# A change to a kernel

A Trainium2 kernel in raw Bass for eight cores. Each change is traced through the code before it is run; then its result is given, and at the end why.

## The inputs

The reference program's inputs, by name, type and shape, before any split over the cores:

~~~text
x: float32 [5120, 64]
adj: float32 [5120, 5120]
L0_gnn_W_u: float32 [64, 64]
L0_gnn_diag_u: float32 [2048]
L0_gnn_par_u: float32 [2]
L0_gnn_W_i: float32 [64, 64]
L0_gnn_diag_i: float32 [3072]
L0_gnn_par_i: float32 [2]
L0_gnn_ln_gamma: float32 [64]
L0_gnn_ln_beta: float32 [64]
L1_gnn_W: float32 [64, 64]
L1_gnn_Theta: float32 [64, 64]
L1_gnn_Wq: float32 [64, 64]
L1_gnn_bq: float32 [64]
L1_gnn_Wv: float32 [64, 64]
L1_gnn_bv: float32 [64]
~~~

## The kernel

This version passes the check below. Parts that the changes do not touch are left out, as marked.

~~~python
import math
import numpy as np
import concourse.bass as bass
import concourse.mybir as mybir
FP32 = mybir.dt.float32
FP32R = mybir.dt.float32r
INT32 = mybir.dt.int32
ALU = mybir.AluOpType
ACT = mybir.ActivationFunctionType
AX = mybir.AxisListType
P = 128
N = 5120
D = 64
# ... lines 14 to 20 left out
OWN = N // CORES
OB = OWN // P
OUB = NU // CORES // P
PANELS = (1024, 1024, 1024, 1024, 512, 256, 256)
PANEL_AT = tuple(sum(PANELS[:n]) for n in range(len(PANELS)))
CHUNK = (512, 512, 512, 512, 512, 256, 256)
CHUNKS_OF = tuple(cols // chunk for cols, chunk in zip(PANELS, CHUNK))
# ... lines 28 to 30 left out
TILE = OB * max(PANELS)
PARTS = CORES
PART = OB
SMALL = 4 * D + NB + 4
def units():
    out = [(0, 0, 2), (0, 2, 3)] + [(0, first, OB) for first in range(OB, NB, OB)]
    for panel in range(1, LATE):
        out += [(panel, first, OB) for first in range(0, NB, OB)]
    out += [(LATE, 0, OB), (LATE, OB, OB)] + [(panel, 0, OB) for panel in range(LATE + 1, len(PANELS))]
    out += [(LATE, first, OB) for first in range(2 * OB, NB, OB)]
    for panel in range(LATE + 1, len(PANELS)):
        out += [(panel, first, OB) for first in range(OB, NB - OB, OB)]
        out += [(panel, NB - OB, OB)] if panel < len(PANELS) - 1 else [(panel, NB - OB, 3), (panel, NB - 2, 2)]
    return out
def places():
    out, fill, at, nth, ends = [], 0, 0, 0, [0]
    for u, (panel, _, n) in enumerate(UNITS):
        size = n * PANELS[panel]
# ... lines 49 to 64 left out
PANEL_END = [max(u for u, unit in enumerate(UNITS) if unit[0] == panel) + 1 for panel in range(len(PANELS))]
EDGE_AT = [(panel, OB) for panel in range(1, len(PANELS))]
ROWS_AT = {(panel, (2 + j) * OB): (2 * j, 2) for panel in range(1, len(PANELS)) for j in range(PANELS[panel - 1] // P // 2)}
TOP_AT = (LATE, 5 * OB)
GATHER_AT, NEAR = UNITS.index((len(PANELS) - 2, 6 * OB, OB)), 3
COPY_ROWS_AT, FOLD_AT = (len(PANELS) - 1, 2 * OB), (len(PANELS) - 1, 4 * OB)
# ... lines 71 to 80 left out
LN_EPS = 1e-5
# ... lines 82 to 84 left out
LOWEST = -3.0e38
NO_EDGE_BELOW = 0.99 * math.log(N * min(THRESHOLDS)) / 2
# ... lines 87 to 90 left out
    def __init__(self, eng, sem, n=0):
        self.eng, self.sem, self.n = eng, sem, n
# ... lines 93 to 96 left out
def newton(nc, link, y, v, tmp):
    link(nc.vector.tensor_tensor(tmp, y, y, ALU.mult))
    link(nc.vector.scalar_tensor_tensor(tmp, tmp, -0.5, v, ALU.mult, ALU.mult))
    link(nc.vector.scalar_tensor_tensor(y, tmp, 1.5, y, ALU.add, ALU.mult))
def inv_sqrt(nc, link, out, v, sd, tmp):
    link(nc.vector.reciprocal(out, sd))
    newton(nc, link, out, v, tmp)
# ... lines 104 to 112 left out
    def new(self, name, shape, dt=FP32):
        size = 4
        for n in shape[1:]:
            size *= n
        return self.at(name, self.take(size), shape, dt)
class Kernel:
    def __init__(self, nc, ins, out):
# ... lines 120 to 161 left out
        self.gamma = m.at("gamma", o + 5376, [P, D])
# ... lines 163 to 169 left out
        self.own_out = m.at("own_rows_out", region[0], [P, OB, D])
# ... lines 171 to 181 left out
        self.squares = m.new("squares", [P, 2, NB])
        self.ssq_xw, self.sq_n = self.squares[:, 0, :], self.squares[:, 1, :]
# ... lines 184 to 208 left out
        self.ps = nc.alloc_psum_tensor("ps", [P, 8 * BANK], FP32)
    def sem(self, name):
        assert name not in self.sems, name
        self.sems[name] = self.spare.pop(0) if self.spare else self.nc.alloc_semaphore(name)
        return self.sems[name]
# ... lines 214 to 231 left out
    def bank(self, b, cols=BANK, first=0, rows=slice(0, P)):
        return self.ps[rows, b * BANK + first:b * BANK + first + cols]
# ... lines 234 to 305 left out
def by_blocks(k, tag, wide, tall, scale=None):
# ... lines 307 to 309 left out
    with nc.Block() as block:
# ... lines 311 to 324 left out
        def _(dve):
            for b in range(NQ // 2):
                dve.wait_ge(turned, b + 1)
                for h in range(2):
                    src = k.bank(6 + b % 2).rearrange("p (m h d) -> p m h d", h=2, d=D)[:, :, h, :]
                    if scale is None:
                        done = nc.vector.tensor_copy(tall_v[:, b, h], src)
                    else:
                        s = scale[:].rearrange("p (q h m) -> p q h m", h=2, m=PER)[:, b, h]
# ... lines 334 to 337 left out
def embed_and_columns(k):
# ... lines 339 to 356 left out
        link = Chain(pool, pool_own)
# ... lines 358 to 363 left out
    def root(act, part):
        act.wait_ge(ln_var, part + 1)
        nc.scalar.activation(k.rows2[:, blocks(part)], k.rows[:, blocks(part)], ACT.Sqrt).then_inc(ln_sd, 1)
# ... lines 367 to 390 left out
    def vector(dve):
        link = Chain(dve, own)
        def norm(part):
# ... lines 394 to 398 left out
            link(nc.vector.reduce_sum(rows3, x, AX.X))
# ... lines 400 to 402 left out
            link(nc.vector.reduce_sum(rows, sq, AX.X))
            nc.vector.tensor_scalar(rows, rows, 1.0 / D, LN_EPS, ALU.mult, ALU.add).then_inc(ln_var, 1)
# ... lines 405 to 409 left out
        def embed(part):
# ... lines 411 to 414 left out
            nc.vector.tensor_tensor(k.emb[:, b, :], k.emb[:, b, :], k.h[:, b, :], ALU.add).then_inc(e_ready, 1)
# ... lines 416 to 428 left out
        link(nc.vector.tensor_tensor(k.x1[:], k.xin[:], k.beta[:].unsqueeze(1).to_broadcast(whole), ALU.add))
        link(nc.vector.tensor_tensor(k.x1[:], k.x1[:], k.h[:], ALU.add))
# ... lines 431 to 456 left out
def network_and_features(k):
# ... lines 458 to 461 left out
    h2_done, h2_copied = k.sem("h2_done"), k.sem("h2_copied")
    back, back_read = k.sem("h2_back"), k.sem("h2_back_read")
    var, root, own = k.sem("pair_var"), k.sem("pair_root"), k.sem("pair_own")
# ... lines 465 to 477 left out
        earlier = [e for e in order[:order.index(event)] if bank_of[e] == bank_of[event] and (before or isinstance(e, int))]
# ... lines 479 to 483 left out
    with nc.Block() as block:
        @block.sync
        def _(sp):
            sp.wait_ge(zeroed, 3)
            for dst, src in ((k.gamma[:], i["ln_gamma"].partition_broadcast(P)),
# ... lines 489 to 509 left out
        def _(act):
            def step(p, r, turn):
# ... lines 512 to 516 left out
                for g in range(TGS):
                    if before and g == 1:
                        act.wait_ge(h2_done, p)
# ... lines 520 to 523 left out
                    if before and g in ROOTS_AT:
                        act.wait_ge(var, 2 * (p - 1) + ROOTS_AT.index(g) + 1)
                        nc.scalar.activation(k.pair[1][:], k.pair[0][:], ACT.Sqrt).then_inc(root, 1)
# ... lines 527 to 529 left out
                    if before and g == V_AT + 2:
                        act.wait_ge(v_ready, p)
                        for j in range(2):
                            b = NB - 2 - 2 * (p - 1) + j
                            nc.scalar.activation(k.xw_sq[:, 0:D], k.vw[:, j, D:2 * D], ACT.Square,
                                                 accum_out=k.ssq_xw[:, b:b + 1]).then_inc(xw_own, 1)
                            act.wait_ge(xw_own, 4 * (p - 1) + 2 * j + 1)
                            nc.scalar.activation(k.xw_sq[:, 0:D], k.ln_out[:, j, :], ACT.Square,
                                                 accum_out=k.sq_n[:, b:b + 1]).then_inc(xw_own, 1)
                            act.wait_ge(xw_own, 4 * (p - 1) + 2 * j + 2)
                    if before and g == Q_AT + 1:
                        act.wait_ge(q_done, p)
                        nc.scalar.activation(k.stat_op[:, (NB - 2 * p) * P:(NB - 2 * p + 2) * P], k.bank(Q_BANK, 2 * P), ACT.Identity,
                                             bias=k.b_q8[:], scale=1.0).then_inc(q_hi, 1)
# ... lines 544 to 546 left out
        def _(dve):
# ... lines 548 to 553 left out
            def norm(t, which):
# ... lines 555 to 558 left out
                nc.vector.tensor_scalar(k.pair[0][:], k.mv[:, :, 1:2], LN_EPS, None, ALU.add).then_inc(var, 1)
# ... lines 560 to 563 left out
            def step(t, r, turn):
# ... lines 565 to 571 left out
                link(nc.vector.tensor_tensor(k.ln_out[:], k.ln_out[:], k.gamma[:].unsqueeze(1).to_broadcast(two), ALU.mult))
                link(nc.vector.tensor_tensor(k.ln_in[:], k.ln_out[:], pair_of(k.x1, t), ALU.add))
# ... lines 574 to 580 left out
                nc.vector.tensor_tensor(k.vw[:], k.bank(V_BANK, 4 * D).rearrange("p (j c) -> p j c", j=2),
                                        k.b_vw[:].unsqueeze(1).to_broadcast([P, 2, 2 * D]), ALU.add).then_inc(v_ready, 1)
# ... lines 583 to 585 left out
                nc.vector.scalar_tensor_tensor(op, k.bank(Q_BANK, 2 * P, rows=low), k.b_q8[low, :], op.bitcast(FP32),
                                               ALU.add, ALU.subtract).then_inc(q_lo, 1)
# ... lines 588 to 590 left out
        def _(pe):
# ... lines 592 to 594 left out
            def step(p, r, turn):
# ... lines 596 to 623 left out
                def product(q, g):
# ... lines 625 to 631 left out
                    if g == TGS - 1:
                        done.then_inc(h2_done, 1)
# ... lines 634 to 687 left out
def features_operand(k, tag):
# ... lines 689 to 695 left out
    with nc.Block() as block:
        @block.scalar
        def _(act):
            act.wait_ge(own, 1)
            nc.scalar.activation(k.inv_norms[:], k.squares[:], ACT.Sqrt).then_inc(root, 1)
# ... lines 701 to 709 left out
        def _(dve):
            link = Chain(dve, own)
            link(nc.vector.tensor_scalar(k.squares[:], k.squares[:], NORM_MIN, None, ALU.max))
            dve.wait_ge(root, 1)
            inv_sqrt(nc, link, k.inv_norms[:], k.squares[:], k.inv_norms[:], k.norms[:])
            link(nc.vector.tensor_tensor(k.norms[:], k.inv_norms[:], k.squares[:], ALU.mult))
# ... lines 716 to 718 left out
            link(nc.vector.reciprocal(k.inv_norm[:], k.rows3[:]))
# ... lines 720 to 735 left out
def softmax_pass(k, tag, first_slot, loaded, ready):
# ... lines 737 to 746 left out
    with nc.Block() as block:
# ... lines 748 to 788 left out
        def _(act):
            def step(s, r, turn):
                act.wait_ge(neg_max, s + 1)
                w = rows_of(r)
                nc.scalar.activation(w[:], w[:], ACT.Exp, bias=k.nmax[r % 2][:],
                                     accum_out=k.z[:, s:s + 1]).then_inc(exp_done, 1)
# ... lines 795 to 797 left out
        def _(dve):
            nc.vector.memset(k.bank(4, 3 * BANK), 0.0).then_inc(zeroed, 1)
            def inverse(s, r):
                at_least(dve, summed, s - LAG)
                at_least(dve, exp_done, s)
                nc.vector.reciprocal(k.rz_blk[(r - 1) % 2][:], k.z[:, s - 1:s]).then_inc(rz_ready, 1)
            def step(s, r, turn):
# ... lines 805 to 809 left out
                for ch, (start, width, _) in enumerate(chunks):
                    cols = slice(start, start + width)
                    at_least(dve, scored, NCH * s + ch + 1)
                    nc.vector.tensor_tensor_reduce(out=rows[:, cols], in0=scores(k, chunks, bufs, r, ch), in1=rows[:, cols],
                                                   scale=1.0, scalar=LOWEST, op0=ALU.mult, op1=ALU.max,
                                                   accum_out=k.mx[:, ch:ch + 1]).then_inc(masked, 1)
# ... lines 816 to 818 left out
                nc.vector.tensor_reduce(k.nmax[r % 2][:], k.mx[:, 0:NCH], AX.X, ALU.max, negate=True).then_inc(neg_max, 1)
# ... lines 820 to 823 left out
class Across:
# ... lines 825 to 831 left out
        nc.tensor.transpose(k.bank(self.banks[0], P, rows=slice(0, 1)), column[:], k.ident[:]).then_inc(self.row, 1)
# ... lines 833 to 835 left out
    def vector(self, dve, out, sign=1.0):
        k, nc = self.k, self.k.nc
        dve.wait_ge(self.row, 1)
        nc.vector.tensor_reduce(k.row1[0:1, 0:1], k.bank(self.banks[0], P, rows=slice(0, 1)), AX.X, self.op)\
# ... lines 840 to 843 left out
def component_mask(k, tag, layer):
# ... lines 845 to 847 left out
    total = Across(k, f"{tag}_total", ALU.add, (3, 7))
# ... lines 849 to 851 left out
    with nc.Block() as block:
        @block.scalar
        def _(act):
# ... lines 855 to 859 left out
            nc.scalar.activation(k.rows3[:], k.rows[:], ACT.Exp, bias=k.one[1][:], accum_out=k.one[0][:]).then_inc(total.column, 1)
# ... lines 861 to 881 left out
        def _(dve):
# ... lines 883 to 890 left out
            link(nc.vector.tensor_tensor(k.rows[:], k.rows[:], k.structural[:], ALU.add))
            nc.vector.reduce_max(k.one[0][:], k.rows[:], AX.X).then_inc(top.column, 1)
            top.vector(dve, k.one[1], -1.0)
            total.vector(dve, k.one[2])
            link(nc.vector.reciprocal(k.one[3][:], k.one[2][:]))
# ... lines 896 to 915 left out
def prune_pass(k, tag, threshold):
# ... lines 917 to 922 left out
    with nc.Block() as block:
# ... lines 924 to 962 left out
        def _(act):
            def step(s, r, turn):
                act.wait_ge(neg_max, s + 1)
                w = k.work[r % 2]
                nc.scalar.activation(w[:], w[:], ACT.Exp, bias=k.nmax[r % 2][:],
                                     accum_out=k.z[:, s:s + 1]).then_inc(exp_done, 1)
# ... lines 969 to 971 left out
        def _(dve):
            def finish(s, r):
                w, inverse = k.work[(r - 1) % 2], k.rz_blk[(r - 1) % 2]
                at_least(dve, exp_done, s)
                nc.vector.reciprocal(inverse[:], k.z[:, s - 1:s]).then_inc(own, 1)
# ... lines 977 to 979 left out
                nc.vector.scalar_tensor_tensor(w[:], w[:], k.comp_mask[:, s - 1:s], k.ring[(r - 1) % RING_B][:],
                                               ALU.mult, ALU.mult, accum_out=k.conn[:, s - 1:s]).then_inc(pruned, 1)
            def step(s, r, turn):
# ... lines 983 to 987 left out
                for ch, (start, width, _) in enumerate(CHUNKS):
                    cols = slice(start, start + width)
                    at_least(dve, scored, NCH * s + ch + 1)
                    nc.vector.tensor_tensor_reduce(out=k.work[r % 2][:, cols], in0=scores(k, CHUNKS, bufs, r, ch),
                                                   in1=k.ring[r][:, cols], scale=1.0, scalar=LOWEST, op0=ALU.mult,
                                                   op1=ALU.max, accum_out=k.mx[:, ch:ch + 1]).then_inc(masked, 1)
                dve.wait_ge(masked, NCH * (s + 1))
                nc.vector.tensor_reduce(k.nmax[r % 2][:], k.mx[:], AX.X, ALU.max, negate=True).then_inc(neg_max, 1)
# ... lines 996 to 1000 left out
def queries(k, tag):
# ... lines 1002 to 1010 left out
    with nc.Block() as block:
        @block.scalar
        def _(act):
            for g in range(groups):
# ... lines 1015 to 1018 left out
                for j in range(2):
                    nc.scalar.activation(q_columns(g, j), q_bank(j), ACT.Identity, bias=k.b_q8[:], scale=1.0).then_inc(q_hi, 1)
# ... lines 1021 to 1035 left out
        def _(dve):
            low = slice(D, P)
            for g in range(groups):
                for j in range(2):
                    dve.wait_ge(q_hi, 2 * g + j + 1)
                    nc.vector.scalar_tensor_tensor(q_columns(g, j, low), q_bank(j, low), k.b_q8[low, :],
                                                   q_columns(g, j, low).bitcast(FP32), ALU.add, ALU.subtract)\
                      .then_inc(q_lo, 1)
def rows_times(k, tag, src, weights, bank, cols, consume, before=None, scalar_before=None):
# ... lines 1045 to 1084 left out
def values(k, tag):
# ... lines 1086 to 1097 left out
    def consume(dve, g, view):
        link, b = state["link"], slice(g * PER, (g + 1) * PER)
        link(nc.vector.tensor_tensor(k.tall[:, b, :], view[:, :, 0:D], k.g_b[:].unsqueeze(1).to_broadcast([P, PER, D]),
                                     ALU.add))
        link(nc.vector.tensor_copy(k.g_xw[:], view[:, :, D:2 * D]))
        link(nc.vector.tensor_tensor(k.g_xw[:], k.g_xw[:], k.g_xw[:], ALU.mult))
        link(nc.vector.reduce_sum(k.ssq_xw[:, b], k.g_xw[:], AX.X))
        link(nc.vector.tensor_tensor(k.g_xw[:], k.n1[:, b, :], k.n1[:, b, :], ALU.mult))
        link(nc.vector.reduce_sum(k.sq_n[:, b], k.g_xw[:], AX.X))
        return nc.vector.tensor_copy(k.one[0][:], k.ones[:])
    rows_times(k, tag, k.n1, k.g_w[:], 2, 2 * D, consume, before)
def node_operand(k, tag, layer):
    nc, i = k.nc, k.i
    weights, own = k.sem(f"{tag}_weights"), k.sem(f"{tag}_own")
    var, root = k.sem(f"{tag}_degrees"), k.sem(f"{tag}_roots")
    top = Across(k, f"{tag}_max", ALU.max, (4, 5))
    total = Across(k, f"{tag}_total", ALU.add, (6, 7))
    with nc.Block() as block:
# ... lines 1116 to 1124 left out
        def _(act):
            act.wait_ge(top.out, 1)
            nc.scalar.activation(k.rows3[:], k.rows[:], ACT.Exp, bias=k.one[1][:], accum_out=k.one[0][:])\
              .then_inc(total.column, 1)
            act.wait_ge(var, 1)
            nc.scalar.activation(k.structural[:], k.z[:], ACT.Sqrt).then_inc(root, 1)
        @block.vector
        def _(dve):
            link = Chain(dve, own)
            link(nc.vector.tensor_tensor(k.rows[:], k.conn[:], k.feat_mag[:], ALU.mult))
            nc.vector.reduce_max(k.one[0][:], k.rows[:], AX.X).then_inc(top.column, 1)
            top.vector(dve, k.one[1], -1.0)
            link(nc.vector.tensor_scalar(k.z[:], k.conn[:], EPS, None, ALU.max))
            nc.vector.tensor_copy(k.mx[:, 0:1], k.z[:, 0:1]).then_inc(var, 1)
# ... lines 1139 to 1141 left out
            link(nc.vector.reciprocal(k.one[3][:], k.one[2][:]))
# ... lines 1143 to 1152 left out
def edge_degrees(k, tag):
    nc = k.nc
    out, moved, turned, own = k.sem(f"{tag}_out"), k.sem(f"{tag}_moved"), k.sem(f"{tag}_turned"), k.sem(f"{tag}_own")
    with nc.Block() as block:
# ... lines 1157 to 1174 left out
        def _(dve):
# ... lines 1176 to 1178 left out
            link(nc.vector.reciprocal(k.rz[:], k.rows[:]))
# ... lines 1180 to 1183 left out
    with nc.Block() as block:
        @block.sync
        def _(sp):
            load_ring(k, sp, k.hp_v, loaded, used, RING_B, True, True)
        @block.scalar
        def _(act):
            def step(s, r, turn):
                for q in range(NQ):
                    act.wait_ge(turned, NQ * s + q + 1)
                    nc.scalar.activation(k.adj_t[q % 4][:], k.bank(q % 4), ACT.Copy).then_inc(copied, 1)
            for s in range(NB):
                step(s, s % RING_B, s // RING_B)
        @block.vector
        def _(dve):
            def step(s, r, turn):
                at_least(dve, used, s + 1)
                b = NB - 1 - s
                nc.vector.tensor_copy(k.g_dv[:], k.structural[:, b:b + 1]).then_inc(read, 1)
                at_least(dve, read, 2 * s + 1)
                nc.vector.tensor_scalar(k.msg[:, b, :], k.bank(6 + r % 2, D), k.g_dv[:], None, ALU.mult)\
                  .then_inc(read, 1)
                dve.wait_ge(read, 2 * s + 2)
            for s in range(NB):
                step(s, s % RING_B, s // RING_B)
        @block.tensor
        def _(pe):
            def step(s, r, turn):
                wait_loaded(pe, loaded, r, turn, True)
                rows = k.ring[slot_of(r, RING_B, True)]
                at_least(pe, read, 2 * s - 2)
                for q in range(NQ + 2):
                    if q < NQ:
                        at_least(pe, copied, NQ * s + q - 3)
                        for m in range(PER):
                            c = q * BANK + m * P
                            done = nc.tensor.transpose(k.bank(q % 4, P, m * P), rows[:, c:c + P], k.ident[:])
                        done.then_inc(turned, 1)
                    if q >= 2:
                        f = q - 2
                        pe.wait_ge(copied, NQ * s + f + 1)
                        for m in range(PER):
                            done = nc.tensor.matmul(k.bank(6 + r % 2, D), k.adj_t[f % 4][:, m * P:(m + 1) * P],
                                                    k.tall[:, f * PER + m, :], start=f == 0 and m == 0,
                                                    stop=f == NQ - 1 and m == PER - 1)
                done.then_inc(used, 1)
            for s in range(NB):
                step(s, s % RING_B, s // RING_B)
def remaining_edges(k, tag, layer):
    nc = k.nc
    prune_pass(k, f"{tag}_prune", THRESHOLDS[layer])
    node_operand(k, f"{tag}_node", layer)
    column_pass(k, f"{tag}_agg", k.hp_v, k.tall, RING_B, degrees=True)
    edge_degrees(k, f"{tag}_deg")
    by_blocks(k, f"{tag}_agg", k.wide, k.tall, k.rz)
    row_pass(k, f"{tag}_msg")
    own = k.sem(f"{tag}_out_own")
    state = {}
    def before(dve):
        state["link"] = Chain(dve, own)
    def consume(dve, g, view):
        b = slice(g * PER, (g + 1) * PER)
        if layer == 0:
            return nc.vector.tensor_scalar(k.n1[:, b, :], view, 0.0, None, ALU.max)
        state["link"](nc.vector.tensor_scalar(k.tall[:, b, :], view, 0.0, None, ALU.max))
        return nc.vector.tensor_tensor(k.x1[:, b, :], k.x1[:, b, :], k.tall[:, b, :], ALU.add)
    rows_times(k, f"{tag}_out", k.msg, k.theta[:], 2, D, consume, before)
class OwnRows:
    def __init__(self, k):
        nc, i = k.nc, k.i
        m = Memory(nc, k.buffers_at)
        self.slab_v = [[i[f"slab{c}"][OWN * at:OWN * (at + cols)].rearrange("(p b n) -> p b n", p=P, b=OB)
                        for at, cols in zip(PANEL_AT, PANELS)] for c in range(CORES)]
        self.x_v = i["x_turned"]
        self.ring = [m.new(f"own_ring{r}", [P, TILE]) for r in range(SLOTS)]
        turned = [m.new(f"own_turned{r}", [P, 2 * PER, OWN]) for r in range(2)]
        self.turned = [turned[p % 2][:, 0:cols // P, :] for p, cols in enumerate(PANELS[:LATE])]
        self.turned += [turned[LATE % 2][:, at:at + cols // P, :] for at, cols in zip(LATE_AT[LATE:], PANELS[LATE:])]
        self.greatest_of = self.turned[:LATE] + [turned[LATE % 2][:]]
        self.emb = m.new("own_emb", [P, NB, D])
        x_at = m.take(4 * NB * D)
# ... lines 1264 to 1270 stand in the diff
        self.rest = m.new("own_rest", [P, OB, D])
        self.edge = [m.at(f"own_edge{r}", x_at + r * 4 * 2 * PER * D, [P, 2 * PER, D]) for r in range(2)]
# ... lines 1273 to 1286 stand in the diff
    nc, i, o = k.nc, k.i, OwnRows(k)
    loaded = [k.sem_list(f"own_tile_loaded{nth}", SLOTS) for nth in range(NTHS)]
    tile_used = k.sem("own_tile_used")
    x_loaded, weights = k.sem_list("own_x_loaded", PARTS), k.sem("own_weights_loaded")
    constants, vector_own = k.sem("own_constants_made"), k.sem("own_vector_own")
    var_ready, root_ready, h_ready = k.sem("own_var_ready"), k.sem("own_root_ready"), k.sem("own_h_ready")
    ht_done, ht_copied, hw_done, e_ready = k.sem("own_ht_done"), k.sem("own_ht_copied"), k.sem("own_hw_done"), k.sem("own_e_ready")
    own_turned, own_copied = k.sem("own_turned"), k.sem("own_copied")
    edge_out = k.sem("own_edge_out")
# ... lines 1296 to 1307 stand in the diff
        return slice(part * PART, (part + 1) * PART)
    def tile(u):
        panel, _, n = UNITS[u]
        cols = PANELS[panel]
        slot, at, _, _ = PLACES[u]
        return o.ring[slot][:, at:at + n * cols].rearrange("p (b c) -> p b c", c=cols)
    def groups_before(panel):
        return OB * sum(CHUNKS_OF[:panel])
    def own_groups(u):
        panel, first, n = UNITS[u]
        return [(groups_before(panel) + b * CHUNKS_OF[panel] + q, b, b - first, q)
                for b in range(first, min(first + n, OB)) for q in range(CHUNKS_OF[panel])]
    def load_tile(sp, u):
        panel, first, n = UNITS[u]
        slot, _, nth, used = PLACES[u]
        at_least(sp, tile_used, used)
        if u >= GATHER_AT:
            near_slot, _, near_nth, _ = PLACES[u - NEAR]
            sp.wait_ge(loaded[near_nth][near_slot], LOADED_AT[u - NEAR])
        slab, b = first // OB, first % OB
        sp.dma_start(tile(u), o.slab_v[slab][panel][:, b:b + n, :]).then_inc(loaded[nth][slot], 16)
    def sync_stream(sp):
        for u in range(len(UNITS)):
            if u < PARTS:
                sp.dma_start(o.x[:, blocks(u), :], o.x_v[:, blocks(u), :]).then_inc(x_loaded[u], 16)
            if u == 0:
                sp.dma_start(o.small[:], i["small"]).then_inc(weights, 16)
            load_tile(sp, u)
        sp.wait_ge(x1_ready, OB)
        sp.dma_start(k.out_v, o.rest[:]).then_inc(k.first_stored, 16)
    def gpsimd_stream(pool):
        link = Chain(pool, constants)
# ... lines 1340 to 1346 stand in the diff
        link(nc.gpsimd.tensor_scalar(o.centre[:], o.fold[:], -1.0 / D, None, ALU.add))
        link(nc.gpsimd.memset(o.centre2[:], 0.0))
# ... lines 1349 to 1354 stand in the diff
            if n == groups_before(panel) and 2 <= panel <= LATE:
                act.wait_ge(rows_done, panel - 1)
                act.wait_ge(greatest_done, panel - 1)
            m = CHUNK[panel] // P
            act.wait_ge(own_turned, n + 1)
            nc.scalar.activation(o.turned[panel][:, q * m:(q + 1) * m, b * P:(b + 1) * P],
                                 k.bank(TURN_BANKS[n % 2], CHUNK[panel]).rearrange("p (m c) -> p m c", c=P), ACT.Copy)\
              .then_inc(own_copied, 1)
    def copy_edge(act, panel):
        act.wait_ge(tile_used, PANEL_END[panel])
        at_least(act, edge_turned, panel - 1)
        nc.scalar.activation(o.wide[panel % 2][:, 0:CHUNK[panel]], k.bank(PANEL_BANK[panel], CHUNK[panel]), ACT.Copy)\
          .then_inc(edge_out, 1)
    def scalar_units(act, units):
        for u in units:
            panel, first, n = UNITS[u]
            copy_own(act, u)
            if u < PARTS:
                part = u
                for j, rows in enumerate((PER, PART - PER)):
                    act.wait_ge(ht_done, 2 * part + j + 1)
                    at_least(act, hw_done, part)
                    nc.scalar.activation(o.h_t[j][:], k.bank(HT_BANKS[j], rows * P, rows=slice(0, D)), ACT.Copy).then_inc(ht_copied, 1)
                if 1 <= part < PARTS - 1:
                    root(act, part + 1)
            if first + n == NB:
                copy_edge(act, panel)
            if (panel, first) == COPY_ROWS_AT:
                act.wait_ge(rows_done, LAST)
                nc.scalar.activation(o.h2_t[:, 0:ROW_COLS], k.bank(ROW_BANKS[0], ROW_COLS), ACT.Copy).then_inc(h2_out, 1)
    def root(act, part):
        act.wait_ge(var_ready, part + 1)
        nc.scalar.activation(o.root[:, blocks(part)], o.var[:, blocks(part)], ACT.Sqrt).then_inc(root_ready, 1)
    def scalar_stream(act):
# ... lines 1389 to 1400 stand in the diff
        turned = k.bank(EDGE_BANK, m * halves * D).rearrange("p (m h d) -> p h m d", h=halves, d=D)
        dve.wait_ge(edge_turned, panel + 1)
        at_least(dve, rows_done, panel - 1)
        nc.vector.tensor_copy(by_chunk, turned).then_inc(edge_read, 1)
    def vector_stream(dve):
        link = Chain(dve, vector_own)
        def norm(part):
            b = blocks(part)
            shape = [P, PART, D]
            x, mean, var, rstd, tmp = o.x[:, b, :], o.mean[:, b], o.var[:, b], o.root[:, b], o.tmp[:, b]
            dve.wait_ge(x_loaded[part], 16)
# ... lines 1412 to 1419 stand in the diff
            inv_sqrt(nc, link, rstd, var, rstd, tmp)
            link(nc.vector.tensor_tensor(o.centred[:], o.centred[:], rstd.unsqueeze(2).to_broadcast(shape), ALU.mult))
            nc.vector.tensor_scalar(o.emb[:, b, :], o.centred[:], 0.0, None, ALU.max).then_inc(h_ready, 1)
            dve.wait_ge(h_ready, part + 1)
        def embed(part):
            b = blocks(part)
            dve.wait_ge(hw_done, part + 1)
            link(nc.vector.tensor_tensor(o.h[:], k.bank(HW_BANK, PART * D).rearrange("p (b d) -> p b d", d=D),
                                         o.diag[:, b].unsqueeze(2).to_broadcast([P, PART, D]), ALU.mult))
            nc.vector.tensor_tensor(o.emb[:, b, :], o.emb[:, b, :], o.h[:], ALU.add).then_inc(e_ready, 1)
        def scale_diag():
            dve.wait_ge(weights, 16)
# ... lines 1432 to 1437 stand in the diff
            link(nc.vector.tensor_tensor(o.rest[:], o.x[:, 0:OB, :], o.beta.unsqueeze(1).to_broadcast([P, OB, D]), ALU.add))
            link(nc.vector.tensor_tensor(o.rest[:], o.rest[:], o.emb[:, 0:OB, :], ALU.add))
        def greatest(panel):
            dve.wait_ge(own_copied, groups_before(panel + 1 if panel < LATE else len(PANELS)))
            rows = o.greatest_of[panel].rearrange("p b r -> p (b r)")
            nc.vector.tensor_reduce(o.greatest[:, panel:panel + 1], rows, AX.X, ALU.max, apply_absolute_value=True)\
              .then_inc(greatest_done, 1)
        def flag():
            dve.wait_ge(greatest_done, LATE + 1)
            nc.vector.tensor_reduce(o.top[:], o.greatest[:], AX.X, ALU.max).then_inc(top_ready, 1)
            dve.wait_ge(top_turned, 1)
            dve.wait_ge(k.begun, 1)
# ... lines 1450 to 1455 stand in the diff
        own_rest()
        for part in range(PARTS):
            embed(part)
            if part + 2 < PARTS:
                norm(part + 2)
        for panel in range(LATE):
            greatest(panel)
            read_edge(dve, panel)
        greatest(LATE)
# ... lines 1465 to 1487 stand in the diff
        for j, rows in enumerate((PER, PART - PER)):
            for m in range(rows):
                done = nc.tensor.transpose(k.bank(HT_BANKS[j], P, m * P, slice(0, D)),
                                           o.emb[:, part * PART + j * PER + m, :], o.ident[:])
            done.then_inc(ht_done, 1)
    def embed_h(pe, part):
        pe.wait_ge(ht_copied, 2 * part + 2)
        at_least(pe, e_ready, part)
        for n in range(PART):
            done = nc.tensor.matmul(k.bank(HW_BANK, D, n * D), o.h_t[n // PER][:, n % PER * P:(n % PER + 1) * P],
                                    o.w[0 if n < OUB else 1], start=True, stop=True)
        done.then_inc(hw_done, 1)
    def turn_own(pe, u):
        for n, b, at, q in own_groups(u):
            at_least(pe, own_copied, n - 1)
            for m in range(CHUNK[UNITS[u][0]] // P):
                c = q * CHUNK[UNITS[u][0]] + m * P
                done = nc.tensor.transpose(k.bank(TURN_BANKS[n % 2], P, m * P), tile(u)[:, at, c:c + P], o.ident[:])
            done.then_inc(own_turned, 1)
    def products(pe, u):
        panel, first, n = UNITS[u]
        cols, chunks = CHUNK[panel], CHUNKS_OF[panel]
        for at in range(n):
            b = first + at
            if panel == 0 and b % PART == 0:
                pe.wait_ge(e_ready, b // PART + 1)
            for q in range(chunks):
                half = q if chunks == 2 else b % 2
                done = nc.tensor.matmul(k.bank(PANEL_BANK[panel], cols, rows=slice(D * half, D * half + D)),
                                        o.emb[:, b, :], tile(u)[:, at, q * cols:(q + 1) * cols],
                                        start=b == (0 if chunks == 2 else half), stop=True, skip_group_check=True)
        done.then_inc(tile_used, 1)
    def turn_edge(pe, panel):
        pe.wait_ge(edge_out, panel + 1)
        at_least(pe, edge_read, panel)
        if panel == LATE:
            pe.wait_ge(top_read, 1)
        for m in range(CHUNK[panel] // P):
            part = o.wide[panel % 2][:, m * P:(m + 1) * P]
            if CHUNKS_OF[panel] == 2:
                done = nc.tensor.matmul(k.bank(EDGE_BANK, P, m * P), part, o.centre2[:].rearrange("p h d -> p (h d)"),
                                        start=True, stop=True)
            else:
                done = nc.tensor.matmul(k.bank(EDGE_BANK, D, m * D), part, o.centre[:], start=True, stop=True)
        done.then_inc(edge_turned, 1)
    def row_products(pe, panel, first, count):
        pe.wait_ge(edge_read, panel + 1)
        pe.wait_ge(own_copied, groups_before(panel + 1))
        for j in range(first, first + count, 2):
            for n, bank in enumerate(ROW_BANKS):
                for h in range(2):
                    done = nc.tensor.matmul(k.bank(bank, ROW_COLS, rows=slice(D * h, D * h + D)),
                                            o.edge[panel % 2][:, j + h, :],
                                            o.turned[panel][:, j + h, n * ROW_COLS:(n + 1) * ROW_COLS],
                                            start=panel == 0 and j == 0, stop=True, skip_group_check=True)
        if first + count == PANELS[panel] // P:
            done.then_inc(rows_done, 1)
    def fold_rows(pe):
# ... lines 1546 to 1551 stand in the diff
        for u in units:
            panel, first, n = UNITS[u]
            slot, _, nth, _ = PLACES[u]
            pe.wait_ge(loaded[nth][slot], LOADED_AT[u])
            turn_own(pe, u)
            if u < PARTS:
                turn_h(pe, u)
                if u == 0:
                    pe.wait_ge(weights, 16)
                    embed_h(pe, u)
            products(pe, u)
            if 0 < u < PARTS:
                embed_h(pe, u)
            if (panel, first) in EDGE_AT:
                turn_edge(pe, panel - 1)
            if (panel, first) in ROWS_AT:
                row_products(pe, panel - 1, *ROWS_AT[panel, first])
            if (panel, first) == TOP_AT:
                pe.wait_ge(edge_read, LATE)
                pe.wait_ge(top_ready, 1)
                nc.tensor.transpose(k.bank(TOP_BANK, P, rows=slice(0, 1)), o.top[:], o.ident[:]).then_inc(top_turned, 1)
            if (panel, first) == FOLD_AT:
                fold_rows(pe)
    def tensor_stream(pe):
        pe.wait_ge(constants, 10)
        tensor_units(pe, range(len(UNITS)))
        turn_edge(pe, LAST)
        pe.wait_ge(edge_read, len(PANELS))
        for b in range(OB):
            for m in range(PANELS[LAST] // P):
                done = nc.tensor.matmul(k.bank(H2_BANKS[b], D), o.turned[LAST][:, m, b * P:(b + 1) * P],
                                        o.edge[LAST % 2][:, m, :], start=False, stop=True, skip_group_check=True)
            done.then_inc(h2_done, 1)
    with nc.Block() as block:
        @block.sync
        def _(sp):
            sync_stream(sp)
        @block.gpsimd
        def _(pool):
            gpsimd_stream(pool)
        @block.scalar
        def _(act):
            scalar_stream(act)
        @block.vector
        def _(dve):
            vector_stream(dve)
        @block.tensor
        def _(pe):
            tensor_stream(pe)
def select_own(k):
    nc, o = k.nc, k.own_out
    placed, summed, stored = k.sem("place_loaded"), k.sem("chosen_summed"), k.sem("chosen_stored")
    with nc.Block() as block:
        @block.sync
        def _(sp):
            sp.dma_start(k.place[:], k.i["place"].partition_broadcast(P)).then_inc(placed, 16)
            sp.wait_ge(summed, 2 * CORES + 1)
            sp.wait_ge(k.first_stored, 16)
            sp.dma_start(k.out_v, o[:]).then_inc(stored, 16)
            sp.wait_ge(stored, 16)
        @block.vector
        def _(dve):
            link = Chain(dve, summed)
            link(nc.vector.memset(o[:], 0.0))
            dve.wait_ge(placed, 16)
            for c in range(CORES):
                for mine, first, n in ((slice(0, OUB), OUB * c, OUB), (slice(OUB, OB), UB + (OB - OUB) * c, OB - OUB)):
                    link(nc.vector.scalar_tensor_tensor(o[:, mine, :], k.x1[:, first:first + n, :], k.place[:, c:c + 1],
                                                        o[:, mine, :], ALU.mult, ALU.add))
def both_layers(k):
    k.fresh_semaphores()
    embed_and_columns(k)
    network_and_features(k)
    features_operand(k, "att")
    softmax_pass(k, "att", 0, k.sem_list("att_loaded", RING_A), True)
    component_mask(k, "comp", 0)
    k.fresh_semaphores()
    remaining_edges(k, "l0", 0)
    k.fresh_semaphores()
    values(k, "l1_v")
# ... lines 1632 to 1650 left out
    for engine in nc.engines.values():
# ... lines 1652 to 1664 left out
def build_program(nc, shapes):
    ins = {name: nc.dram_tensor(name, shape, FP32, kind="ExternalInput").ap() for name, shape in shapes.items()}
    out = nc.dram_tensor("own_out", (P, OB, D), FP32, kind="ExternalOutput").ap()
# ... lines 1668 to 1671 left out
def by_panel(slab):
    panels = [slab[:, at:at + cols].reshape(OB, P, cols) for at, cols in zip(PANEL_AT, PANELS)]
# ... lines 1674 to 1685 left out
    for core in range(CORES):
# ... lines 1687 to 1702 left out
~~~

## The check

Each version is built for the chip and then run in the instruction-level simulator with its race detector on. The run must end, and the outputs must be finite and agree with the reference within bounds. A version can fail by a data race, a semaphore race, a deadlock, NaN or inf, wrong values, a read of memory that it has not written, or a refusal by the build. The simulator fills memory that was never written with NaN and refuses most reads of bytes that still belong to an earlier tile.

## Change 1, to the kernel above

~~~diff
--- before.py
+++ after.py
@@ -1264,7 +1264,7 @@
         self.x = m.at("own_x", x_at, [P, NB, D])
         self.h = m.new("own_h", [P, PART, D])
         self.centred = m.new("own_centred", [P, PART, D])
-        self.squares = m.new("own_squares", [P, PART, D])
+        self.squares = m.new("own_squares", [P, PART, D + 1])
         self.h_t = [m.new(f"own_h_t{j}", [D, cols]) for j, cols in enumerate((BANK, (PART - PER) * P))]
         self.h2_t = m.new("own_h2_t", [P, OWN])
         self.wide = [m.new(f"own_wide{j}", [P, BANK]) for j in range(2)]
@@ -1273,14 +1273,14 @@
         self.ident = m.new("own_ident", [P, P])
         self.fold, self.centre = m.new("own_fold", [P, D]), m.new("own_centre", [P, D])
         self.centre2 = m.new("own_centre2", [P, 2, D])
-        self.eps = m.new("own_eps", [P, 1])
         self.small = m.new("own_small", [P, SMALL])
         self.w = [self.small[0:D, j * D:(j + 1) * D] for j in range(2)]
         self.beta, self.gamma = self.small[:, 2 * D:3 * D], self.small[:, 3 * D:4 * D]
         self.diag, self.par = self.small[:, 4 * D:4 * D + NB], self.small[:, 4 * D + NB:SMALL]
         self.par_product = m.new("own_par_product", [P, 2])
         self.mean, self.var, self.root, self.tmp = (m.new(f"own_{n}", [P, NB]) for n in ("mean", "var", "root", "tmp"))
-        self.h2_ssq, self.h2_sd, self.h2_inv = (m.new(f"own_h2_{n}", [P, OB]) for n in ("ssq", "sd", "inv"))
+        self.less_half = m.new("own_less_half", [P, 1])
+        self.h2_ssq, self.h2_inv = (m.new(f"own_h2_{n}", [P, OB]) for n in ("ssq", "inv"))
         self.greatest, self.top = m.new("own_greatest", [P, LATE + 1]), m.new("own_top", [P, 1])
         self.top_one = m.new("own_top_one", [1, 1])
 def own_rows(k):
@@ -1296,12 +1296,12 @@
     edge_turned, edge_read = k.sem("own_edge_turned"), k.sem("own_edge_read")
     rows_done, greatest_done = k.sem("own_rows_done"), k.sem("own_greatest_done")
     top_ready, top_turned, top_read = k.sem("own_top_ready"), k.sem("own_top_turned"), k.sem("own_top_read")
-    h2_out, h2_done, h2_squared, h2_root = k.sem("own_h2_out"), k.sem("own_h2_done"), k.sem("own_h2_squared"), k.sem("own_h2_root")
-    x1_ready = k.sem("own_x1_ready")
+    h2_out, h2_done, h2_squared, h2_inv = k.sem("own_h2_out"), k.sem("own_h2_done"), k.sem("own_h2_squared"), k.sem("own_h2_inv")
+    x1_ready, eps_set = k.sem("own_x1_ready"), k.sem("own_eps_set")
     PANEL_BANK = (2, 3, 2, 3, 2, 4, 3)
     HT_BANKS, HW_BANK, EDGE_BANK, TURN_BANKS = (4, 5), 3, 5, (6, 7)
     ROW_BANKS, TOP_BANK = (0, 1), EDGE_BANK
-    H2_BANKS = (0, 1, 2, 6, 7)
+    H2_BANKS = (2, 4, 6, 7, 0)
     ROW_COLS = OWN // len(ROW_BANKS)
     LAST = len(PANELS) - 1
     def blocks(part):
@@ -1340,7 +1340,7 @@
         nc.gpsimd.memset(o.top_one[:], 0.0).then_inc(k.begun, 1)
         link(nc.gpsimd.memset(o.ident[:], 0.0))
         link(nc.gpsimd.memset(o.fold[:], 0.0))
-        link(nc.gpsimd.memset(o.eps[:], LN_EPS))
+        link(nc.gpsimd.memset(o.less_half[:], -0.5))
         for tensor, base, cols in ((o.ident, 0, P), (o.fold, 0, D), (o.fold, -D, D)):
             link(nc.gpsimd.affine_select(out=tensor[:], in_=tensor[:], compare_op=ALU.not_equal, fill=1.0,
                                          base=base, pattern=[[-1, cols]], channel_multiplier=1))
@@ -1349,6 +1349,9 @@
         for h in range(2):
             rows = slice(D * h, D * h + D)
             link(nc.gpsimd.tensor_copy(o.centre2[rows, h, :], o.centre[rows, :]))
+        for b in range(OB):
+            pool.wait_ge(h2_squared, b + 1)
+            nc.gpsimd.tensor_tensor(o.h2_inv[:, b:b + 1], o.h2_ssq[:, b:b + 1], o.less_half[:], ALU.pow).then_inc(h2_inv, 1)
     def copy_own(act, u):
         panel = UNITS[u][0]
         for n, b, _, q in own_groups(u):
@@ -1389,12 +1392,11 @@
         root(act, 0)
         root(act, 1)
         scalar_units(act, range(len(UNITS)))
+        act.wait_ge(eps_set, OB)
         for b in range(OB):
             act.wait_ge(h2_done, b + 1)
-            nc.scalar.activation(o.squares[:, b, :], k.bank(H2_BANKS[b], D), ACT.Square, accum_out=o.h2_ssq[:, b:b + 1])\
+            nc.scalar.activation(o.squares[:, b, :], k.bank(H2_BANKS[b], D + 1), ACT.Square, accum_out=o.h2_ssq[:, b:b + 1])\
               .then_inc(h2_squared, 1)
-        act.wait_ge(h2_squared, OB)
-        nc.scalar.activation(o.h2_sd[:], o.h2_ssq[:], ACT.Sqrt, bias=o.eps[:], scale=1.0 / D).then_inc(h2_root, 1)
     def read_edge(dve, panel):
         halves, m = CHUNKS_OF[panel], CHUNK[panel] // P
         by_chunk = o.edge[panel % 2][:, 0:halves * m, :].rearrange("p (h m) d -> p h m d", m=m)
@@ -1412,8 +1414,8 @@
             link(nc.vector.reduce_sum(mean, x, AX.X))
             link(nc.vector.tensor_scalar(mean, mean, 1.0 / D, None, ALU.mult))
             link(nc.vector.tensor_tensor(o.centred[:], x, mean.unsqueeze(2).to_broadcast(shape), ALU.subtract))
-            link(nc.vector.tensor_tensor(o.squares[:], o.centred[:], o.centred[:], ALU.mult))
-            link(nc.vector.reduce_sum(var, o.squares[:], AX.X))
+            link(nc.vector.tensor_tensor(o.squares[:, :, 0:D], o.centred[:], o.centred[:], ALU.mult))
+            link(nc.vector.reduce_sum(var, o.squares[:, :, 0:D], AX.X))
             nc.vector.tensor_scalar(var, var, 1.0 / D, LN_EPS, ALU.mult, ALU.add).then_inc(var_ready, 1)
             dve.wait_ge(var_ready, part + 1)
             dve.wait_ge(root_ready, part + 1)
@@ -1432,6 +1434,7 @@
             link(nc.vector.tensor_tensor(o.par_product[:, 0:1], o.par[:, 0:1], o.par[:, 1:2], ALU.mult))
             link(nc.vector.tensor_tensor(o.par_product[:, 1:2], o.par[:, 2:3], o.par[:, 3:4], ALU.mult))
             by_slab = o.diag.rearrange("p (s b) -> p s b", b=OB)
+            link(nc.vector.tensor_scalar(o.gamma, o.gamma, math.sqrt(D), None, ALU.mult))
             for cols, product in ((slice(0, OUB), o.par_product[:, 0:1]), (slice(OUB, OB), o.par_product[:, 1:2])):
                 link(nc.vector.tensor_scalar(by_slab[:, :, cols], by_slab[:, :, cols], product, None, ALU.mult))
         def own_rest():
@@ -1450,6 +1453,8 @@
             nc.vector.tensor_reduce(o.top_one[:], k.bank(TOP_BANK, P, rows=slice(0, 1)), AX.X, ALU.max).then_inc(top_read, 1)
             dve.wait_ge(top_read, 1)
             link(nc.vector.tensor_scalar(k.flag[:], o.top_one[:], NO_EDGE_BELOW, None, ALU.is_ge))
+        def set_eps(b):
+            nc.vector.memset(k.bank(H2_BANKS[b], 1, D), math.sqrt(D * LN_EPS)).then_inc(eps_set, 1)
         norm(0)
         scale_diag()
         norm(1)
@@ -1465,23 +1470,24 @@
         flag()
         for panel in range(LATE, LAST):
             read_edge(dve, panel)
-        ssq, sd, inv, tmp = o.h2_ssq, o.h2_sd, o.h2_inv, o.tmp[:, 0:OB]
+        dve.wait_ge(own_copied, groups_before(len(PANELS)))
+        for b in range(OB - 1):
+            set_eps(b)
         dve.wait_ge(rows_done, LAST)
         nc.vector.tensor_copy(o.h2_t[:, ROW_COLS:OWN], k.bank(ROW_BANKS[1], ROW_COLS)).then_inc(h2_out, 1)
+        dve.wait_ge(h2_out, 2)
+        set_eps(OB - 1)
         read_edge(dve, LAST)
+        def scale(b):
+            dve.wait_ge(h2_inv, b + 1)
+            nc.vector.scalar_tensor_tensor(o.rest[:, b, :], o.centred[:, b, :], o.h2_inv[:, b:b + 1], o.rest[:, b, :],
+                                           ALU.mult, ALU.add).then_inc(x1_ready, 1)
         for b in range(OB):
             dve.wait_ge(h2_squared, b + 1)
-            if b == OB - 1:
-                link(nc.vector.tensor_scalar(tmp, ssq[:], 1.0 / D, LN_EPS, ALU.mult, ALU.add))
-                link(nc.vector.reciprocal(inv[:], tmp))
             link(nc.vector.tensor_tensor(o.centred[:, b, :], k.bank(H2_BANKS[b], D), o.gamma, ALU.mult))
-        dve.wait_ge(h2_root, 1)
-        link(nc.vector.tensor_tensor(inv[:], sd[:], inv[:], ALU.mult))
-        link(nc.vector.scalar_tensor_tensor(tmp, inv[:], -0.5, sd[:], ALU.mult, ALU.mult))
-        link(nc.vector.scalar_tensor_tensor(inv[:], tmp, 1.5, inv[:], ALU.add, ALU.mult))
-        for b in range(OB):
-            nc.vector.scalar_tensor_tensor(o.rest[:, b, :], o.centred[:, b, :], inv[:, b:b + 1], o.rest[:, b, :],
-                                           ALU.mult, ALU.add).then_inc(x1_ready, 1)
+            if b > 0:
+                scale(b - 1)
+        scale(OB - 1)
     def turn_h(pe, part):
         pe.wait_ge(h_ready, part + 1)
         at_least(pe, ht_copied, 2 * part)
@@ -1546,6 +1552,7 @@
         pe.wait_ge(h2_out, 2)
         pe.wait_ge(own_copied, groups_before(len(PANELS)))
         for b in range(OB):
+            pe.wait_ge(eps_set, b + 1)
             nc.tensor.matmul(k.bank(H2_BANKS[b], D), o.h2_t[:, b * P:(b + 1) * P], o.fold[:],
                              start=True, stop=True, skip_group_check=True)
     def tensor_units(pe, units):
~~~

### Trace

1. The diff, in order.
- `squares`: `[P, PART, D]` becomes `[P, PART, D + 1]`.
- `eps` and `h2_sd` go; `less_half` `[P, 1]` arrives.
- Semaphores: `h2_root` goes; `h2_inv` and `eps_set` arrive. `H2_BANKS` becomes `(2, 4, 6, 7, 0)`.
- Pool: a -0.5 memset replaces the eps memset; a loop computes `pow` into `o.h2_inv`.
- ACT: waits `eps_set` at OB and squares D + 1 PSUM columns; the final Sqrt goes.
- `norm`: slices `squares` to 0:D. `scale_diag`: multiplies `o.gamma` by sqrt(D).
- DVE: `set_eps` memsets column D of each H2 bank; the Newton tail becomes a pipelined `scale(b)`.
- PE: `fold_rows` waits `eps_set`, b + 1.

2. Layout. The sliced `squares` in `norm` has shape `[P, 5, 64]` on both sides of the product and of the reduction. `TILE = OB * max(PANELS)` and the five `H2_BANKS` entries agree with OB = 5. Growth of `squares` is 5 * 4 = 20 bytes, `h2_sd` gives back 20, and `less_half` equals `eps` in size. The net is nothing. Offsets remain multiples of 4, which is the element alignment that the Trainium skill's SBUF page asks for.

3. Does the Pool constant count still reach PE's `pe.wait_ge(constants, 10)`? Links: ident, fold and less_half memsets (3), three affine selects (6), centre (7), centre2 memset (8), two copies for h = 0, 1 (10). The new loop increments `h2_inv`, not `constants`, so 10 stands. PE can begin before the loop blocks.

4. The panel order settles bank lifetimes. `self.turned` reaches panels 4, 5, 6 through `LATE_AT[LATE:]`; `2 <= panel <= LATE`, and panels 4 to 6 sum to 1024 columns, consistent with LATE = 4. LAST = 6. `PANEL_BANK` gives panel 4 bank 2, panel 5 bank 4 and panel 6 bank 3.

5. Can `set_eps(0)` hit bank 2 while panel 4 still uses it? DVE first runs `read_edge` for panels 4 and 5. For panel 4 it waits `edge_turned` >= 5. PE increments that after `edge_out` >= 5, which ACT increments after copying bank 2, itself after `tile_used` reaches `PANEL_END[4]`. So the last product and the last read both precede the memset, and no later panel names bank 2.

6. Bank 4, for `set_eps(1)`: `read_edge(dve, 5)` waits `edge_turned` >= 6, behind `edge_out` >= 6, behind the copy of panel 5. `HT_BANKS` use of bank 4 belongs to parts 0 to 7, long before. Panel 6 is accumulating then, but in bank 3, which `H2_BANKS` avoids. The early unit (5, 0, OB) also writes bank 4, but it is counted by the same `PANEL_END[5]`, so it closes too.

7. Banks 6 and 7, for `set_eps(2)` and `set_eps(3)`: `dve.wait_ge(own_copied, groups_before(len(PANELS)))` requires every ACT copy out of the turn banks. Each copy waited for its transpose, and `own_groups` yields nothing after the last one. Both banks are idle.

8. Bank 0, for `set_eps(4)`: ROW_BANKS 0 and 1 finish at `rows_done` 6, from (6, 2*OB). ACT copies bank 0 and DVE copies bank 1, each adding one to `h2_out`. `dve.wait_ge(h2_out, 2)` needs both, so ACT's read of bank 0 has ended. One producer alone cannot give 2.

9. Is there a cycle in the new waits? At FOLD_AT (6, 20) PE waits `h2_out` 2, then `eps_set` 1..5. DVE reaches `eps_set` 4 after `edge_turned` 6, issued at EDGE_AT (6, 5), and reaches 5 after `rows_done` 6, issued at ROWS_AT (6, 10). Both come earlier on PE's queue. ACT's `h2_out` share sits at its unit (6, 10) and needs only `rows_done`. Only then does DVE wait `edge_turned` 7, which PE gives after all units. The chain is acyclic.

10. Does the fold destroy column D? `fold_rows` uses `start=True` over columns 0:64 of the bank. The PSUM page of the Trainium skill says that `first_mm` clears bits over the whole bank, not data, and unwritten bytes keep old data readable by ScalarE. The final matmuls use `start=False` on the same 0:64: bits were set by the fold, so they add. Column 64 is named by no matmul after the memset, hence keeps sqrt(D * LN_EPS). The same page says a DVE write sets no bits; this column needs none, since nothing accumulates there. Folds for b = 0..4 use five different banks, so no start clears another group.

11. Access overlap at the tail. For b = 0 ACT waits `h2_done` 1 and reads bank 2 while PE may write bank 4. DVE reads bank 2 only after `h2_squared` 1, and ACT is then on bank 4. At b = 2, ACT has bank 6, DVE at most bank 4, PE bank 7 or later. At b = 4 ACT has bank 0. No bank × quadrant is shared at one time. The memsets precede the fold in the same bank by `pe.wait_ge(eps_set, b + 1)`. Row products to banks 0 and 1 have ended.

12. Statistic. ACT's accumulator is sum(h²) + D * LN_EPS. Pool raises that to -0.5. With gamma scaled by sqrt(D), the factor is gamma / sqrt(sum/D + LN_EPS), the old formula without the Newton step. Is the scaled gamma read anywhere else? In the printed own-row code `o.gamma` occurs only in the final product; `norm` multiplies by `rstd`, and `own_rest` uses `o.beta`. The later layers' `k.gamma` is another tensor, loaded from `ln_gamma`. The scaling is linked after `dve.wait_ge(weights, 16)`, and `scale_diag()` is called once.

13. Pool operands: `o.h2_ssq` column b, `o.less_half`, `o.h2_inv`, all SBUF fp32 `[P, 1]`, so PSUM is not touched. `less_half` is written under that name by a linked memset. `pool.wait_ge(h2_squared, b + 1)` covers the accumulator column. Neighbouring Pool instructions write disjoint columns and read nothing from each other, so cross-core staleness does not arise. The base is positive because of the eps term. Whether the builder takes `ALU.pow` in Pool's `tensor_tensor` is something the Trainium skill does not say; nothing printed rejects it.

14. DVE tail. b = 0 multiplies gamma into `centred[:, 0]`. b = 1 waits `h2_squared` 2, links its product, then `scale(0)` waits `h2_inv` 1. At the end `scale(4)` waits `h2_inv` 5. `centred` was linked, `rest` was linked in `own_rest`, and each slice is updated once. `x1_ready` totals 5 = OB for the Sync store. `h2_inv` has one producer (Pool), `eps_set` one (DVE), `h2_squared` one (ACT). The removed `h2_root` wait goes with the removed Sqrt, and `sd` and `inv` have no printed users left.

15. ACT's `squares` write is `[P, 65]` from `k.bank(H2_BANKS[b], D + 1)`, matching widths. Its older DVE accesses in `norm` precede through `h_ready`, `ht_done` and PE's products. Column D of `squares` is written by ACT and read by nobody.

16. Weighing: no fault survives. The riskiest new access is ACT's read of column D after a `start=True` fold in the same bank. It rests on clear-bits-not-data and on `pe.wait_ge(eps_set, b + 1)` with `act.wait_ge(eps_set, OB)`. Residual doubt is the `pow` operation on Pool. The forecast is that the version passes.

Verdict before the run: it passes the check (chance of passing: 86 in 100).

### Result

The version passed the check. It also gave the right result on a Trainium2 chip.

## Why change 1 passed

A near version failed with a data race:

~~~text
PsumBankConflict: PSUM bank conflict (core 0): DVE WRITE(ps) and the earlier PE WRITE(ps) both use PSUM bank 0, partitions 0-31, and nothing orders them: the earlier instruction is PE instruction #805 and engine DVE is only synchronized with PE instructions through #794.
Prior Instruction I-1913 :  PE Matmult wait:S[own_copied]>=55 out=[dt.float32@ps_set:[[4096, 128], [1, 64]]] in=[dt.float32@own_fold_178_set:[[64, 128], [1, 64]], dt.float32@own_h2_t_171_set:[[640, 128], [1, 128]]] start_tensor_calc=True stop_tensor_calc=True tile_size=(128, 128) tile_position=(0, 0) 
[cut]
~~~

From that version to this one:

~~~diff
--- before.py
+++ after.py
@@ -1302,5 +1302,5 @@
     HT_BANKS, HW_BANK, EDGE_BANK, TURN_BANKS = (4, 5), 3, 5, (6, 7)
     ROW_BANKS, TOP_BANK = (0, 1), EDGE_BANK
-    H2_BANKS = (0, 1, 2, 6, 7)
+    H2_BANKS = (2, 4, 6, 7, 0)
     ROW_COLS = OWN // len(ROW_BANKS)
     LAST = len(PANELS) - 1
@@ -1454,4 +1454,6 @@
             dve.wait_ge(top_read, 1)
             link(nc.vector.tensor_scalar(k.flag[:], o.top_one[:], NO_EDGE_BELOW, None, ALU.is_ge))
+        def set_eps(b):
+            nc.vector.memset(k.bank(H2_BANKS[b], 1, D), math.sqrt(D * LN_EPS)).then_inc(eps_set, 1)
         norm(0)
         scale_diag()
@@ -1469,10 +1471,11 @@
         for panel in range(LATE, LAST):
             read_edge(dve, panel)
+        dve.wait_ge(own_copied, groups_before(len(PANELS)))
+        for b in range(OB - 1):
+            set_eps(b)
         dve.wait_ge(rows_done, LAST)
         nc.vector.tensor_copy(o.h2_t[:, ROW_COLS:OWN], k.bank(ROW_BANKS[1], ROW_COLS)).then_inc(h2_out, 1)
         dve.wait_ge(h2_out, 2)
-        dve.wait_ge(own_copied, groups_before(len(PANELS)))
-        for b in range(OB):
-            nc.vector.memset(k.bank(H2_BANKS[b], 1, D), math.sqrt(D * LN_EPS)).then_inc(eps_set, 1)
+        set_eps(OB - 1)
         read_edge(dve, LAST)
         def scale(b):
@@ -1550,4 +1553,5 @@
         pe.wait_ge(own_copied, groups_before(len(PANELS)))
         for b in range(OB):
+            pe.wait_ge(eps_set, b + 1)
             nc.tensor.matmul(k.bank(H2_BANKS[b], D), o.h2_t[:, b * P:(b + 1) * P], o.fold[:],
                              start=True, stop=True, skip_group_check=True)
~~~

The easiest place to break is the single-column memset that DVE puts in a bank PE is about to fold into. `set_eps` writes column D and `fold_rows` writes columns 0:64, so no bytes overlap. The Trainium skill's PSUM page still counts this as a collision: two engines in one bank × quadrant at the same time, disjoint columns included. `pe.wait_ge(eps_set, b + 1)` before each fold orders the pair.

The near version had no such wait. There PE's fold and DVE's memsets both followed `h2_out` 2 and the 55 `own_copied` counts, and nothing ran between the two engines. The message shows that race: PE's Matmult on `own_fold` and `own_h2_t` against a DVE write in bank 0, the first entry of the old `H2_BANKS`. The DVE instruction is not printed, but the memset is the only DVE write to `ps` in the own-row code.

In this version four memsets move ahead of the `rows_done` wait. That is safe because `H2_BANKS` now begins with 2, 4, 6, 7, which are free once `read_edge` for panels 4 and 5 and the `own_copied` wait are past. Bank 0, a row bank, is last; its `set_eps(OB - 1)` follows `dve.wait_ge(h2_out, 2)`, after ACT has copied it out.

The trace in hindsight. Steps 5 to 8 free each bank before its memset, and step 11 decides the case by quoting `pe.wait_ge(eps_set, b + 1)`, the wait that the near version lacked. The recounts hold: 10 constants, `rows_done` 6 from (6, 10), fold at (6, 20), and 5 for both `eps_set` and `x1_ready`.

The result settles step 13's open doubt: `ALU.pow` in Pool's `tensor_tensor` is accepted by the build and gives right values, on the chip as well. Step 10's reading, that column D survives the fold's `start=True`, also fits both results. Step 4 took LATE = 4 from printed sums, since its definition is left out.

To carry over. Check also that the bank's previous readers have finished before that write.
